# A change to a kernel

A Trainium2 kernel in Tile for eight cores. Each change is traced through the code before it is run; then its result is given, and at the end why.

## The inputs

From the reference program:

~~~python
kernel_name = 'mk_decoder_preln_d1_seqx_r4_f9f6ab'
~~~

The reference program's inputs, by name, type and shape, before any split over the cores:

~~~text
x: bfloat16 [8, 256, 256]
ctx_1024: bfloat16 [8, 256, 256]
L0_attn_Wq: bfloat16 [256, 256]
L0_attn_bq: bfloat16 [256]
L0_attn_Wk: bfloat16 [256, 256]
L0_attn_bk: bfloat16 [256]
L0_attn_Wv: bfloat16 [256, 256]
L0_attn_bv: bfloat16 [256]
L0_attn_Wo: bfloat16 [256, 256]
L0_attn_bo: bfloat16 [256]
L0_xattn_Wq: bfloat16 [256, 256]
L0_xattn_Wk: bfloat16 [256, 256]
L0_xattn_Wv: bfloat16 [256, 256]
L0_xattn_Wfc: bfloat16 [256, 256]
L0_ffn_gamma: bfloat16 [256]
L0_ffn_beta: bfloat16 [256]
L0_ffn_Wg: bfloat16 [8, 256]
L0_ffn_W1: bfloat16 [8, 256, 1024]
L0_ffn_b1: bfloat16 [8, 1024]
L0_ffn_W2: bfloat16 [8, 1024, 256]
L0_ffn_b2: bfloat16 [8, 256]
~~~

## The kernel

This version passes the check below. Lines that stand in the diff are not repeated here, as marked.

~~~python
import numpy as np
import ml_dtypes
from concourse import bass, mybir
F32 = mybir.dt.float32
BF = mybir.dt.bfloat16
I32 = mybir.dt.int32
U32 = mybir.dt.uint32
AF = mybir.ActivationFunctionType
OP = mybir.AluOpType
AX = mybir.AxisListType
ET = mybir.EngineType
P = 128
EPS = 1e-5
W = 256
def input_shard_spec():
    ax = ("core_a", "core_b", "hbm")
    return {"x": (ax, None, None), "ctx_1024": (ax, None, None)}
def kernel(tc, ins, outs):
    nc = tc.nc
    with (
        tc.sbuf_pool(name="sb", bufs=1) as sb,
        tc.sbuf_pool(name="rot", bufs=4) as rot,
        tc.psum_pool(name="ps", bufs=6) as ps,
    ):
        body(tc, nc, ins, outs[0], sb, rot, ps)
def body(tc, nc, ins, out, sb, rot, ps):
    V, S, G, T, SY = nc.vector, nc.scalar, nc.gpsimd, nc.tensor, nc.sync
    g = lambda n: ins["L0_" + n]
    cb_ = np.zeros((P, 392), np.float32)
    cb_[:, 0:128] = np.eye(128)
    cb_[:, 128:256] = np.kron(np.eye(8), np.ones((16, 16)))
    cb_[:, 256:264] = np.kron(np.eye(8), np.ones((16, 1)))
    cb_[:, 264:392] = np.triu(np.ones((128, 128)), 1)
    cdram = nc.inline_tensor(cb_.astype(ml_dtypes.bfloat16), name="consts_bf")
    iodram = nc.inline_tensor(np.tile(np.arange(1, W + 1), (P, 1)).astype(ml_dtypes.bfloat16), name="consts_io")
    def bank(dt=F32, shape=None):
        return ps.tile(shape or [P, 512], dt, name="bank", tag="bank")
    def ld(eng, name, shape, src, dt=BF):
        t = sb.tile(shape, dt, name=name)
        eng.dma_start(out=t[:], in_=src)
        return t
    nat = lambda ap: ap.rearrange("(t p) d -> p t d", p=P)
    row = lambda ap: ap.rearrange("(o d) -> o d", o=1)
    S.preload_act_table_set("natural_log_exp_and_others")
    with tc.manual_schedule():
        xs = ld(SY, "xs", [P, 2, 256], nat(ins["x"][0, :, :]))
        cst = ld(S, "cst", [P, 392], cdram[:, :])
        ident, ltri = cst[:, 0:128], cst[:, 264:392]
        wk_n = ld(SY, "wk_n", [P, 2, 256], nat(g("attn_Wk")[:, :]))
        wq_n = ld(SY, "wq_n", [P, 2, 256], nat(g("attn_Wq")[:, :]))
        wv_n = ld(SY, "wv_n", [P, 2, 256], nat(g("attn_Wv")[:, :]))
        cx = ld(SY, "cx", [P, 2, 256], nat(ins["ctx_1024"][0, :, :]))
        wo_n = ld(SY, "wo_n", [P, 2, 256], nat(g("attn_Wo")[:, :]))
        wkv = sb.tile([P, 2, 2, 256], BF, name="wkv")
        SY.dma_start(out=wkv[:, :, 0, :], in_=nat(g("xattn_Wk")[:, :]))
        SY.dma_start(out=wkv[:, :, 1, :], in_=nat(g("xattn_Wv")[:, :]))
        qm = sb.tile([P, 2, 2, 256], BF, name="qm")
        SY.dma_start(out=qm[:, :, 0, :], in_=nat(g("xattn_Wq")[:, :]))
        wfc = sb.tile([P, 2, 264], BF, name="wfc")
        SY.dma_start(out=wfc[:, :, 0:256], in_=nat(g("xattn_Wfc")[:, :]))
        iota = ld(SY, "iota", [P, W], iodram[:, :])
        ones = sb.tile([P, 512], BF, name="ones")
        V.memset(ones[:, 0:256], 1.0)
        brow = sb.tile([P, 4, 256], BF, name="brow")
        V.memset(brow[:], 0.0)
        V.memset(ones[:, 256:512], 1.0)
        vin = sb.tile([P, 256], BF, name="vin")
# ... lines 68 to 82 stand in the diff
            SY.dma_start(out=w1[e][:], in_=g("ffn_W1")[e, :, :].rearrange("(k p) f -> p k f", p=P))
# ... lines 84 to 91 stand in the diff
            t = sb.tile([P, 1], F32, name=name)
            V.memset(t[:], float(val))
            return t[:]
        LN16 = float(0.5 * np.log(65536.0))
        c_eps, c_eps10, c_ln16, c_den = cb("c_eps", EPS), cb("c_eps10", 1e-10 / 1.00001), cb("c_ln16", LN16), cb("c_den", 1e-6)
        def warm(n):
            pw = bank()
            for _ in range(n):
                T.matmul(pw[:], ones[:, 0:P], ones[:], start=True, stop=True)
        def transp(src, ts=(0, 1), pt=None):
            pt = pt or bank(BF, [P, 2, 256])
            for t in ts:
                for k in range(2):
                    T.transpose(pt[:, k, t * P:(t + 1) * P], src[:, t, k * P:(k + 1) * P], ident)
            return pt
        def rsq(dst, src, bias, tag):
            l = rot.tile(list(src.shape), F32, name="l", tag="rsq" + tag)
            S.activation(l[:], src, AF.Ln, bias=bias)
# ... lines 110 to 119 stand in the diff
            V.bn_stats(st[:], xs[:, t, :])
            sts.append(st)
# ... lines 122 to 127 stand in the diff
        S.copy(wkT[:], pt[:])
        pt = transp(wq_n)
# ... lines 130 to 185 stand in the diff
        bet = cols[:, :, 9]
# ... lines 187 to 200 stand in the diff
            for j, r in ((0, vs), (1, None)):
                for t in range(2):
                    rhs = ones[:, 0:P] if r is None else r[:, t, m * P:(m + 1) * P]
                    T.matmul(pz[:, m, j, :], ks[:, t, m * P:(m + 1) * P], rhs, start=(t == 0), stop=(t == 1))
# ... lines 205 to 213 stand in the diff
            junk = rot.tile([P, 256], F32, name="junk")
            S.activation(junk[:], pc[t][:, 0:256], AF.Square, accum_out=nk[:, t:t + 1])
        vvs = []
        for t in range(2):
            vv = rot.tile([P, 256], F32, name="vv")
            S.copy(vv[:], pc[t][:, 256:512])
# ... lines 220 to 229 stand in the diff
        for m in range(2):
            pn = bank(F32, [P, 2, 256])
            for j in (1, 0):
                T.matmul(pn[:, j, :], kvm[:, m, j, :], qT[:, m, :], start=True, stop=True)
# ... lines 234 to 269 stand in the diff
            px = bank()
# ... lines 271 to 288 stand in the diff
        nq = sb.tile([P, 2], F32, name="nq")
        rn = sb.tile([P, 2], F32, name="rn")
        s2 = sb.tile([P, 2], F32, name="s2")
        lg = T2("lg", 8, F32)
        r0 = T2("r0", 8, F32)
        pos_ = []
        for t in range(2):
            po = bank()
            tt = slice(t * P, (t + 1) * P)
            for c in range(2):
                T.matmul(po[:], xT[:, c, tt], qm[:, c, :, :].rearrange("p a b -> p (a b)"), start=(c == 0), stop=(c == 1))
            pos_.append(po)
        for c in range(2):
            V.tensor_tensor(xsq[:, c, :], xT[:, c, :], xT[:, c, :], OP.mult)
# ... lines 303 to 308 stand in the diff
            for j in range(2):
                for k in range(2):
                    T.matmul(pr[:, t, 0:8], cT[:, k, tt], gT[:, j, k, :], start=(j + k == 0), stop=False)
            for j in range(2):
                for k in range(2):
# ... lines 314 to 360 stand in the diff
            V.max(mx[:, t, :], lg[:, t, :])
        for t in range(2):
            V.max_index(ix[:, t, :], mx[:, t, :], lg[:, t, :])
        io8b = io8[:].unsqueeze(1).to_broadcast([P, 2, 8])
# ... lines 365 to 386 stand in the diff
        def load_counts(key):
            eng, et = engs[key]
            k1, kw, k2 = eng.to_reg(1), eng.to_reg(W), eng.to_reg(2)
            _, cnt = nc.values_load_multi_w_load_instructions(ci[0:1, :], engines=[et], min_val=1, max_val=256, skip_runtime_bounds_check_because=WHY)
            for e in range(8):
                r1[key, e], r2[key, e] = eng.shape_register(e), eng.shape_register(8 + e)
            u = [(k1, k1)] * 3
            for e in range(0, 8, 2):
                eng.move_shape(
                    [r1[key, e], r2[key, e], r1[key, e + 1], r2[key, e + 1]],
                    [s for c in (cnt[e], cnt[e + 1]) for s in ([(k1, c)] + u, [(k1, c), (kw, k2)] + u[:2])],
                )
        def d1(ap, key, e):
            return ap.shape_from_register(r1[key, e])
        def d2(ap, key, e):
            return ap.shape_from_register(r2[key, e])
        ye = [T2(f"ye{i}", W) for i in range(2)]
        for y in ye:
            G.memset(y[:], 0.0)
        fsel = sb.tile([P, 8, W], BF, name="fsel")
        G.tensor_copy(fsel[:], ident[:, 0:8].unsqueeze(2).to_broadcast([P, 8, W]))
        acc = ps.tile([P, 2, 256], F32, name="acc", tag="acc", bufs=1)
        def onehot(e):
            pm_ = rot.tile([P, 2, W], BF, name="pm", bufs=3)
            for t in range(2):
                V.tensor_scalar(pm_[:, t, :], iota[:], pos[:, t, e:e + 1], None, OP.is_equal)
            return pm_
        def gather_mm(e, pm_):
            px = bank(F32, [P, 2, W])
            for k in range(2):
                for t in range(2):
                    T.matmul(d1(px[:, k, :], "pe", e), z[:, t, k * P:(k + 1) * P], d1(pm_[:, t, :], "pe", e), start=(t == 0), stop=(t == 1))
            return px
        def gather_ev(e, px):
            xg = rot.tile([P, 2, W], BF, name="xg", bufs=2)
# ... lines 422 to 440 stand in the diff
                ph = bank(F32, [P, 2, W])
                T.matmul(d2(ph[:], "pe", e), b1t[:, e, :], d2(fsel[:, 2 * b:2 * b + 2, :], "pe", e), start=True, stop=False, skip_group_check=True)
                for j in range(2):
                    f = 2 * b + j
                    for k in range(2):
                        T.matmul(d1(ph[:, j, :], "pe", e), w1[e][:, k, f * P:(f + 1) * P], d1(xg[:, k, :], "pe", e), start=False, stop=(k == 1), skip_group_check=True)
                S.activation(d2(hh[:, 2 * b:2 * b + 2, :], "act", e), d2(ph[:], "act", e), AF.Gelu_apprx_tanh)
            return hh
        def l2(e, hh):
            py = bank(F32, [P, 2, W])
            for d in range(2):
# ... lines 452 to 538 stand in the diff
    every = sb.tile([P, 8, 512], BF, name="every")
    with tc.collective(replica_groups=[list(range(8))], shared_outs=[every[:]], sems=1) as cc:
        (recv,) = cc.sems
        cc.remote_dma_broadcast_einops(every[:], fin[:].rearrange("p t d -> p (t d)"), remote_sem=recv, repeat="R p f -> S p R f")
        cc.wait_inc(recv, 16, acquire=[every[:]])
    for b in range(8):
        SY.dma_start(out=out[b, :, :].rearrange("(t p) d -> p t d", p=P), in_=every[:, b, :].rearrange("p (t d) -> p t d", t=2))
~~~

## The check

Each version is built for the chip and then run in the instruction-level simulator with its race detector on. The run must end, and the outputs must be finite and agree with the reference within bounds. A version can fail by a data race, a semaphore race, a deadlock, NaN or inf, wrong values, a read of memory that it has not written, or a refusal by the build. The simulator fills memory that was never written with NaN and refuses most reads of bytes that still belong to an earlier tile. Tile gives a tile its slot at its first write; tiles of one tag take their slots in the order in which the code first writes them, while other ready work may be reordered; a deadlock over slots is found when the kernel is built. The race detector takes semaphore waits and drains, with what follows from them, as order. Queue order serves between TensorE's matmuls and transposes, except in the row-tile case below; on another engine it does not order a compute instruction's write after an earlier compute instruction's read, whatever the distance. It also counts as data races, when nothing orders them, two engines on one PSUM bank and 32-partition quadrant, reads included; two matmuls from different row tiles of one tiling mode into one bank and quadrant; and two Pool instructions in which different Q7 cores both read or both write the same 16 partitions, the cores being counted from each operand's start partition. A wait on an engine's compute instruction covers its earlier compute instructions. Most reads of SBUF or PSUM bytes last written under another tensor's name are refused, padding included.

## Change 1, to the kernel above

~~~diff
--- before.py
+++ after.py
@@ -68,15 +68,21 @@
         V.memset(vin[:], 0.0)
         b2n = sb.tile([P, 256], BF, name="b2n")
         V.memset(b2n[:], 0.0)
-        for i, n in enumerate(["attn_bk", "attn_bq", "attn_bv", "attn_bo"]):
+        b1t = sb.tile([P, 8, P], BF, name="b1t")
+        def brow_ld(i, n):
             G.dma_start(out=brow[0:1, i, :], in_=row(g(n)[:]))
+        brow_ld(0, "attn_bk")
         G.dma_start(out=vin[0:8, :], in_=g("ffn_Wg")[:, :])
         G.dma_start(out=vin[8:9, :], in_=row(g("ffn_gamma")[:]))
         G.dma_start(out=vin[9:10, :], in_=row(g("ffn_beta")[:]))
-        b1t = sb.tile([P, 8, P], BF, name="b1t")
+        brow_ld(2, "attn_bv")
+        brow_ld(1, "attn_bq")
+        brow_ld(3, "attn_bo")
         V.memset(b1t[:], 0.0)
+        G.dma_start(out=b2n[0:8, :], in_=g("ffn_b2")[:, :])
         G.dma_start(out=b1t[0:8, :, :], in_=g("ffn_b1")[:, :].rearrange("e (k f) -> k e f", f=P))
-        G.dma_start(out=b2n[0:8, :], in_=g("ffn_b2")[:, :])
+        boc = sb.tile([P, 256], BF, name="boc")
+        G.memset(boc[:], 0.0)
         w1 = [sb.tile([P, 2, 1024], BF, name=f"w1_{e}") for e in range(8)]
         w2 = [sb.tile([P, 8, 256], BF, name=f"w2_{e}") for e in range(8)]
         for e in range(8):
@@ -84,8 +90,6 @@
             SY.dma_start(out=w2[e][:], in_=g("ffn_W2")[e, :, :].rearrange("(k p) d -> p k d", p=P))
         onef = sb.tile([P, P], F32, name="onef")
         V.memset(onef[:], 1.0)
-        boc = sb.tile([P, 256], BF, name="boc")
-        V.memset(boc[:], 0.0)
         gate = sb.tile([P, 2, P], BF, name="gate")
         V.memset(gate[:], 0.0)
         def cb(name, val):
@@ -110,10 +114,11 @@
             S.activation(dst, l[:], AF.Exp, scale=-0.5)
         def T2(name, w=256, dt=BF):
             return sb.tile([P, 2, w], dt, name=name)
-        warm(6)
+        warm(5)
         mv = sb.tile([P, 2, 2], F32, name="mv")
         rstd = sb.tile([P, 2], F32, name="rstd")
-        h, hT, xc = T2("h"), T2("hT"), T2("xc")
+        h, xc = T2("h"), T2("xc")
+        hT = sb.tile([P, 2, 2, P], BF, name="hT")
         sts = []
         for t in range(2):
             st = rot.tile([P, 6], F32, name="st")
@@ -122,6 +127,8 @@
         for t in range(2):
             V.bn_aggr(mv[:, t, :], sts[t][:])
         rsq(rstd[:], mv[:, :, 1], c_eps, "a")
+        for t in range(2):
+            V.tensor_scalar(xc[:, t, :], xs[:, t, :], mv[:, t, 0:1], None, OP.subtract)
         wkT, wqT, wvT, woT, wocT = T2("wkT"), T2("wqT"), T2("wvT"), T2("woT"), T2("wocT")
         wfT, wxqT, cT = T2("wfT"), T2("wxqT"), T2("cT")
         pt = transp(wk_n)
@@ -130,56 +137,18 @@
         S.copy(wqT[:], pt[:])
         for t in range(2):
             V.tensor_scalar(h[:, t, :], xs[:, t, :], mv[:, t, 0:1], rstd[:, t:t + 1], OP.subtract, OP.mult)
-        ph_ = bank(BF, [P, 2, 256])
-        for t in range(2):
-            transp(h, (t,), ph_)
-            V.tensor_copy(hT[:, :, t * P:(t + 1) * P], ph_[:, :, t * P:(t + 1) * P])
-        pt = transp(wv_n)
-        S.copy(wvT[:], pt[:])
-        pt = transp(cx)
-        S.copy(cT[:], pt[:])
-        ks, vs, qT = T2("ks"), T2("vs"), T2("qT")
-        pk = [bank() for _ in range(2)]
-        pq = bank(F32, [P, 2, 256])
-        o1 = ones[:, 0:P]
-        for j, wT in ((0, wkT), (1, wvT)):
-            for t in range(2):
-                dst = pk[t][:, j * 256:(j + 1) * 256]
-                T.matmul(dst, o1, brow[:, 2 * j, :], start=True, stop=False)
-                for k in range(2):
-                    T.matmul(dst, hT[:, k, t * P:(t + 1) * P], wT[:, k, :], start=False, stop=(k == 1))
-        for m in range(2):
-            T.matmul(pq[:, m, :], brow[:, 1, m * P:(m + 1) * P], ones[:, 0:256], start=True, stop=False)
-            for k in range(2):
-                T.matmul(pq[:, m, :], wqT[:, k, m * P:(m + 1) * P], hT[:, k, :], start=False, stop=(k == 1))
-        e_ = T2("phi_e", dt=F32)
-        m_ = T2("phi_m", dt=F32)
-        for t in range(2):
-            V.tensor_scalar(m_[:, t, :], pk[t][:, 0:256], 0.0, None, OP.min)
-            S.activation(e_[:, t, :], m_[:, t, :], AF.Exp)
-        for t in range(2):
-            S.copy(vs[:, t, :], pk[t][:, 256:512])
-        eq, rq = T2("eq", dt=F32), T2("rq", dt=F32)
-        S.activation(rq[:], pq[:], AF.Relu, scale=-1.0)
-        S.activation(eq[:], rq[:], AF.Exp, scale=-1.0)
-        for t in range(2):
-            V.scalar_tensor_tensor(ks[:, t, :], pk[t][:, 0:256], 1.0, e_[:, t, :], OP.add, OP.max)
-        pto = transp(wo_n)
+        for t in range(2):
+            ph_ = bank(BF, [P, 2, P])
+            for k in range(2):
+                T.transpose(ph_[:, k, :], h[:, t, k * P:(k + 1) * P], ident)
+            V.tensor_copy(hT[:, t, :, :], ph_[:])
         small = ps.tile([P, 256], F32, name="small", tag="small", bufs=1)
         for k in range(2):
-            for c in range(2):
-                T.matmul(small[:, k:k + 1], wo_n[:, c, k * P:(k + 1) * P], ones[:, 0:1], start=(c == 0), stop=(c == 1))
-        for k in range(2):
             T.matmul(small[:, 16 + k * 10:26 + k * 10], vin[:, k * P:(k + 1) * P], ident[:, 0:10], start=True, stop=True)
-        pc = [bank() for _ in range(2)]
-        for t in range(2):
-            for k in range(2):
-                T.matmul(pc[t][:], cT[:, k, t * P:(t + 1) * P], wkv[:, k, :, :].rearrange("p a b -> p (a b)"), start=(k == 0), stop=(k == 1))
+        ptv = transp(wv_n)
         cols = sb.tile([P, 2, 10], F32, name="cols")
         V.tensor_copy(cols[:], small[:, 16:36].rearrange("p (k e) -> p k e", k=2))
-        wom = sb.tile([P, 2], F32, name="wom")
-        V.tensor_scalar(wom[:], small[:, 0:2], 1.0 / 256, None, OP.mult)
-        V.tensor_copy(woT[:], pto[:])
+        V.tensor_copy(wvT[:], ptv[:])
         gam = sb.tile([P, 2], F32, name="gam")
         gb = sb.tile([P, 2, 16], F32, name="gb")
         G.tensor_scalar(gam[:], cols[:, :, 8], float(1.00001 ** -0.5), None, OP.mult)
@@ -187,14 +156,59 @@
         for k in range(2):
             G.tensor_scalar(gb[:, k, 0:8], cols[:, k, 0:8], gam[:, k:k + 1], None, OP.mult)
             G.tensor_scalar(gb[:, k, 8:16], cols[:, k, 0:8], cols[:, k, 9:10], None, OP.mult)
-        for t in range(2):
-            G.tensor_scalar(xc[:, t, :], xs[:, t, :], mv[:, t, 0:1], None, OP.subtract)
-        bom = sb.tile([1, 8], F32, name="bom")
-        V.bn_stats(bom[:, 0:6], brow[0:1, 3, :])
-        V.bn_aggr(bom[:, 6:8], bom[:, 0:6])
-        V.tensor_scalar(boc[0:1, :], brow[0:1, 3, :], bom[:, 6:7], None, OP.subtract)
-        io8 = sb.tile([P, 8], F32, name="io8")
-        V.tensor_scalar(io8[:], iota[:, 0:8], -1.0, None, OP.add)
+        ks, vs, qT = T2("ks"), T2("vs"), T2("qT")
+        o1 = ones[:, 0:P]
+        pk = []
+        for t in range(2):
+            pk.append(bank())
+            for k in range(2):
+                T.matmul(pk[t][:, 0:256], hT[:, t, k, :], wkT[:, k, :], start=(k == 0), stop=False)
+            T.matmul(pk[t][:, 0:256], o1, brow[:, 0, :], start=False, stop=True)
+        ptc = transp(cx)
+        S.copy(cT[:], ptc[:])
+        pv = bank(F32, [P, 2, 256])
+        for t in range(2):
+            for k in range(2):
+                T.matmul(pv[:, t, :], hT[:, t, k, :], wvT[:, k, :], start=(k == 0), stop=False)
+            T.matmul(pv[:, t, :], o1, brow[:, 2, :], start=False, stop=True)
+        pq = bank(F32, [P, 2, 256])
+        for m in range(2):
+            for k in range(2):
+                T.matmul(pq[:, m, :], wqT[:, k, m * P:(m + 1) * P], hT[:, :, k, :], start=(k == 0), stop=False)
+            T.matmul(pq[:, m, :], brow[:, 1, m * P:(m + 1) * P], ones[:, 0:256], start=False, stop=True)
+        e_ = T2("phi_e", dt=F32)
+        m_ = T2("phi_m", dt=F32)
+        for t in range(2):
+            V.tensor_scalar(m_[:, t, :], pk[t][:, 0:256], 0.0, None, OP.min)
+            S.activation(e_[:, t, :], m_[:, t, :], AF.Exp)
+        eq, rq = T2("eq", dt=F32), T2("rq", dt=F32)
+        S.copy(vs[:], pv[:])
+        S.activation(rq[:], pq[:], AF.Relu, scale=-1.0)
+        S.activation(eq[:], rq[:], AF.Exp, scale=-1.0)
+        for t in range(2):
+            V.scalar_tensor_tensor(ks[:, t, :], pk[t][:, 0:256], 1.0, e_[:, t, :], OP.add, OP.max)
+        pto = transp(wo_n)
+        for k in range(2):
+            for c in range(2):
+                T.matmul(small[:, k:k + 1], wo_n[:, c, k * P:(k + 1) * P], ones[:, 0:1], start=(c == 0), stop=(c == 1))
+        pc = [bank() for _ in range(2)]
+        for t in range(2):
+            for k in range(2):
+                T.matmul(pc[t][:], cT[:, k, t * P:(t + 1) * P], wkv[:, k, :, :].rearrange("p a b -> p (a b)"), start=(k == 0), stop=(k == 1))
+        wom = sb.tile([P, 2], F32, name="wom")
+        V.tensor_copy(woT[:], pto[:])
+        V.tensor_scalar(wom[:], small[:, 0:2], 1.0 / 256, None, OP.mult)
+        bom = sb.tile([1, 1], F32, name="bom")
+        junkb = sb.tile([1, 256], F32, name="junkb")
+        V.scalar_tensor_tensor(junkb[:], brow[0:1, 3, :], 1.0 / 256, ones[0:1, 0:256], OP.mult, OP.mult, accum_out=bom[:])
+        for k in range(2):
+            G.tensor_scalar(wocT[:, k, :], woT[:, k, :], wom[:, k:k + 1], None, OP.subtract)
+        G.tensor_scalar(boc[0:1, :], brow[0:1, 3, :], bom[:], None, OP.subtract)
+        for k in range(2):
+            T.matmul(small[:, 48:64], onef[:], gb[:, k, :], start=(k == 0), stop=(k == 1))
+        gsb = sb.tile([P, 16], F32, name="gsb")
+        V.tensor_copy(gsb[:], small[:, 48:64])
+        cbias = gsb[:, 8:16]
         kvm = sb.tile([P, 2, 2, P], BF, name="kvm")
         pz = bank(F32, [P, 2, 2, P])
         for m in range(2):
@@ -205,9 +219,6 @@
         mask = cst[:, 128:256].unsqueeze(1).to_broadcast([P, 2, P])
         for m in range(2):
             V.tensor_tensor(kvm[:, m, :, :], pz[:, m, :, :], mask, OP.mult)
-        for k in range(2):
-            T.matmul(small[:, 48:64], onef[:], gb[:, k, :], start=(k == 0), stop=(k == 1))
-        ptf = transp(wfc[:, :, 0:256])
         nk = sb.tile([P, 2], F32, name="nk")
         rk = sb.tile([P, 2], BF, name="rk")
         for t in range(2):
@@ -220,10 +231,10 @@
             vvs.append(vv)
         for m in range(2):
             V.scalar_tensor_tensor(qT[:, m, :], pq[:, m, :], 1.0, eq[:, m, :], OP.add, OP.max)
-        gsb = sb.tile([P, 16], F32, name="gsb")
-        V.tensor_copy(gsb[:], small[:, 48:64])
-        cbias = gsb[:, 8:16]
         V.tensor_scalar(nk[:], nk[:], 1e-24, None, OP.max)
+        S.activation(nk[:], nk[:], AF.Ln, scale=65536.0)
+        S.activation(rk[:], nk[:], AF.Exp, scale=-0.5, bias=c_ln16)
+        ptf = transp(wfc[:, :, 0:256])
         oT = T2("oT")
         ld_, rd = T2("ld_", dt=F32), T2("rd", dt=F32)
         pns = []
@@ -234,36 +245,38 @@
             pns.append(pn)
         for m in range(2):
             S.activation(ld_[:, m, :], pns[m][:, 1, :], AF.Ln, bias=c_den)
+        for m in range(2):
             S.activation(rd[:, m, :], ld_[:, m, :], AF.Exp, scale=-1.0)
-        S.activation(nk[:], nk[:], AF.Ln, scale=65536.0)
-        S.activation(rk[:], nk[:], AF.Exp, scale=-0.5, bias=c_ln16)
-        for k in range(2):
-            G.tensor_scalar(wocT[:, k, :], woT[:, k, :], wom[:, k:k + 1], None, OP.subtract)
+        prod = T2("prod")
+        for t in range(2):
+            V.tensor_tensor(prod[:, t, :], pc[t][:, 0:256], vvs[t][:], OP.mult)
+        for m in range(2):
+            for t in range(2):
+                T.matmul(small[:, 96 + m:97 + m], prod[:, t, m * P:(m + 1) * P], rk[:, t:t + 1], start=(t == 0), stop=(t == 1))
+        ptx = transp(qm[:, :, 0, :])
         gcen = sb.tile([P, 2, 8], F32, name="gcen")
         gT = sb.tile([P, 2, 2, 8], BF, name="gT")
-        V.tensor_copy(wfT[:], ptf[:])
         for k in range(2):
             V.scalar_tensor_tensor(gcen[:, k, :], gsb[:, 0:8], -1.0 / 256, gb[:, k, 0:8], OP.mult, OP.add)
+        V.tensor_copy(wfT[:], ptf[:])
         V.tensor_copy(gT[:, 0, :, :], gcen[:])
+        kvc = sb.tile([P, 2], F32, name="kvc")
+        V.tensor_copy(kvc[:], small[:, 96:98])
         V.tensor_tensor(gT[:, 1, :, :], gcen[:], gT[:, 0, :, :], OP.subtract)
-        prod = T2("prod")
-        for t in range(2):
-            V.tensor_tensor(prod[:, t, :], pc[t][:, 0:256], vvs[t][:], OP.mult)
-        for m in range(2):
-            V.tensor_tensor(oT[:, m, :], pns[m][:, 0, :], rd[:, m, :], OP.mult)
-        for m in range(2):
-            for t in range(2):
-                T.matmul(small[:, 96 + m:97 + m], prod[:, t, m * P:(m + 1) * P], rk[:, t:t + 1], start=(t == 0), stop=(t == 1))
+        for m in range(2):
+            V.tensor_scalar(wxqT[:, m, :], ptx[:, m, :], kvc[:, m:m + 1], None, OP.mult)
         for m in range(2):
             for j in range(2):
                 for k in range(2):
                     T.matmul(small[:, 64 + m * 8:72 + m * 8], wfT[:, k, m * P:(m + 1) * P], gT[:, j, k, :], start=(j + k == 0), stop=(j + k == 2))
-        ptx = transp(qm[:, :, 0, :])
-        kvc = sb.tile([P, 2], F32, name="kvc")
-        V.tensor_copy(kvc[:], small[:, 96:98])
+        for m in range(2):
+            V.tensor_tensor(oT[:, m, :], pns[m][:, 0, :], rd[:, m, :], OP.mult)
         V.tensor_copy(wfc[:, :, 256:264], small[:, 64:80].rearrange("p (m e) -> p m e", m=2))
-        V.tensor_scalar(wxqT[:, 0, :], ptx[:, 0, :], kvc[:, 0:1], None, OP.mult)
-        S.mul(wxqT[:, 1, :], ptx[:, 1, :], kvc[:, 1:2])
+        pa = ps.tile([P, 2, 256], F32, name="pa", tag="acc", bufs=1)
+        for t in range(2):
+            T.matmul(pa[:, t, :], ident, xs[:, t, :], start=(t == 0), stop=False, skip_group_check=True)
+            T.matmul(pa[:, t, :], ident, cx[:, t, :], start=False, stop=False, skip_group_check=True)
+            T.matmul(pa[:, t, :], o1, brow[:, 3, :], start=False, stop=False, skip_group_check=True)
         xT, xsq = T2("x1cT"), T2("xsq")
         pxs = []
         for c in range(2):
@@ -271,18 +284,26 @@
             for t in range(2):
                 T.matmul(px[:, t * P:(t + 1) * P], xc[:, t, c * P:(c + 1) * P], ident, start=(t == 0), stop=False, skip_group_check=True)
             T.matmul(px[:, 0:256], boc[:, c * P:(c + 1) * P], ones[:, 0:256], start=False, stop=False, skip_group_check=True)
-            for m in range(2):
-                T.matmul(px[:, 0:256], wocT[:, m, c * P:(c + 1) * P], oT[:, m, :], start=False, stop=(m == 1), skip_group_check=True)
             pxs.append(px)
+        for m in range(2):
+            for c in range(2):
+                T.matmul(pxs[c][:, 0:256], wocT[:, m, c * P:(c + 1) * P], oT[:, m, :], start=False, stop=(m == 1), skip_group_check=True)
         V.tensor_copy(xT[:, 0, :], pxs[0][:, 0:256])
         S.copy(xT[:, 1, :], pxs[1][:, 0:256])
         mg = sb.tile([P, 2, 8], BF, name="mg")
+        pms = []
         for c in range(2):
-            pm = bank()
+            pm_ = bank()
             for m in range(2):
-                T.matmul(pm[:, 0:264], wxqT[:, m, c * P:(c + 1) * P], wfc[:, m, :], start=(m == 0), stop=(m == 1))
-            S.copy(qm[:, c, 1, :], pm[:, 0:256])
-            V.tensor_copy(mg[:, c, :], pm[:, 256:264])
+                T.matmul(pm_[:, 0:264], wxqT[:, m, c * P:(c + 1) * P], wfc[:, m, :], start=(m == 0), stop=(m == 1))
+            pms.append(pm_)
+        S.copy(qm[:, 0, 1, :], pms[0][:, 0:256])
+        V.tensor_copy(qm[:, 1, 1, :], pms[1][:, 0:256])
+        for c in range(2):
+            V.tensor_copy(mg[:, c, :], pms[c][:, 256:264])
+        for t in range(2):
+            for m in range(2):
+                T.matmul(pa[:, t, :], oT[:, m, t * P:(t + 1) * P], woT[:, m, :], start=False, stop=(m == 1), skip_group_check=True)
         x2 = T2("x2", dt=F32)
         z = T2("z")
         mv2 = sb.tile([P, 2, 2], F32, name="mv2")
@@ -303,6 +324,15 @@
         for t in range(2):
             for c in range(2):
                 T.matmul(small[:, 104 + t:105 + t], xsq[:, c, t * P:(t + 1) * P], ones[:, 0:1], start=(c == 0), stop=(c == 1))
+        y1 = T2("y1", dt=F32)
+        ve1 = sb.tile([P, 2], F32, name="ve1")
+        iv1 = sb.tile([P, 2], F32, name="iv1")
+        lb1 = sb.tile([P, 2], F32, name="lb1")
+        V.tensor_copy(y1[:], pa[:])
+        V.tensor_scalar(ve1[:], small[:, 104:106], 1.0 / 256, EPS, OP.mult, OP.add)
+        V.reciprocal(iv1[:], ve1[:])
+        S.activation(lb1[:], ve1[:], AF.Ln)
+        V.tensor_scalar(lb1[:], lb1[:], -0.5, LN16, OP.mult, OP.add)
         pr = small[:, 112:144].rearrange("p (t e) -> p t e", t=2)
         for t in range(2):
             tt = slice(t * P, (t + 1) * P)
@@ -314,47 +344,31 @@
                     T.matmul(pr[:, t, 0:8], xT[:, k, tt], gT[:, j, k, :], start=False, stop=(j + k == 2))
             for k in range(2):
                 T.matmul(pr[:, t, 8:16], xT[:, k, tt], mg[:, k, :], start=(k == 0), stop=(k == 1))
-        pa = ps.tile([P, 2, 256], F32, name="pa", tag="acc", bufs=1)
-        for t in range(2):
-            T.matmul(pa[:, t, :], ident, xs[:, t, :], start=(t == 0), stop=False, skip_group_check=True)
-            T.matmul(pa[:, t, :], ident, cx[:, t, :], start=False, stop=False, skip_group_check=True)
-            T.matmul(pa[:, t, :], o1, brow[:, 3, :], start=False, stop=False, skip_group_check=True)
-            for m in range(2):
-                T.matmul(pa[:, t, :], oT[:, m, t * P:(t + 1) * P], woT[:, m, :], start=False, stop=(m == 1), skip_group_check=True)
         for t in range(2):
             junk = rot.tile([P, 256], F32, name="junk")
             S.activation(junk[:], pos_[t][:, 0:256], AF.Square, accum_out=nq[:, t:t + 1])
-        y1 = T2("y1", dt=F32)
-        ve1 = sb.tile([P, 2], F32, name="ve1")
-        iv1 = sb.tile([P, 2], F32, name="iv1")
-        lb1 = sb.tile([P, 2], F32, name="lb1")
-        V.tensor_scalar(ve1[:], small[:, 104:106], 1.0 / 256, EPS, OP.mult, OP.add)
-        V.reciprocal(iv1[:], ve1[:])
-        S.activation(lb1[:], ve1[:], AF.Ln)
+        for t in range(2):
+            V.tensor_scalar(nq[:, t:t + 1], nq[:, t:t + 1], iv1[:, t:t + 1], 1e-24, OP.mult, OP.max)
+            S.activation(rn[:, t:t + 1], nq[:, t:t + 1], AF.Ln, scale=65536.0)
+            S.activation(rn[:, t:t + 1], rn[:, t:t + 1], AF.Exp, scale=-0.5, bias=lb1[:, t:t + 1])
         V.tensor_copy(r0[:], pr[:, :, 0:8])
-        V.tensor_copy(y1[:], pa[:])
-        V.tensor_scalar(lb1[:], lb1[:], -0.5, LN16, OP.mult, OP.add)
-        V.tensor_tensor(nq[:], nq[:], iv1[:], OP.mult)
-        V.tensor_scalar(nq[:], nq[:], 1e-24, None, OP.max)
-        S.activation(rn[:], nq[:], AF.Ln, scale=65536.0)
-        for t in range(2):
-            S.activation(rn[:, t:t + 1], rn[:, t:t + 1], AF.Exp, scale=-0.5, bias=lb1[:, t:t + 1])
         sts = []
         for t in range(2):
             V.scalar_tensor_tensor(x2[:, t, :], pos_[t][:, 256:512], rn[:, t:t + 1], y1[:, t, :], OP.mult, OP.add)
+        for t in range(2):
             st = rot.tile([P, 6], F32, name="st")
             V.bn_stats(st[:], x2[:, t, :])
             sts.append(st)
-        warm(8)
+        warm(6)
         for t in range(2):
             V.bn_aggr(mv2[:, t, :], sts[t][:])
         rsq(s2[:], mv2[:, :, 1], c_eps10, "b")
-        s3 = sb.tile([P, 2], F32, name="s3")
-        rsq(s3[:], mv2[:, :, 1], c_eps, "c")
         for t in range(2):
             V.scalar_tensor_tensor(r0[:, t, :], pr[:, t, 8:16], rn[:, t:t + 1], r0[:, t, :], OP.mult, OP.add)
         mx = T2("mx", 8, F32)
         ix = T2("ix", 8, U32)
+        io8 = sb.tile([P, 8], F32, name="io8")
+        V.tensor_scalar(io8[:], iota[:, 0:8], -1.0, None, OP.add)
         for t in range(2):
             V.scalar_tensor_tensor(lg[:, t, :], r0[:, t, :], s2[:, t:t + 1], cbias, OP.mult, OP.add)
         for t in range(2):
@@ -365,22 +379,26 @@
         oh = sb.tile([P, 2, 2, 8], F32, name="oh")
         for j in range(2):
             V.tensor_tensor(oh[:, j, :, :], io8b, ix[:, :, j:j + 1].to_broadcast([P, 2, 8]), OP.is_equal)
-        sel = T2("sel", 8)
-        V.tensor_tensor(sel[:], oh[:, 0, :, :], oh[:, 1, :, :], OP.add)
-        pp = small[:, 160:192]
+        cs = T2("cs", 24)
+        sel = cs[:, :, 16:24]
+        V.tensor_tensor(sel, oh[:, 0, :, :], oh[:, 1, :, :], OP.add)
+        pp = small[:, 160:208]
         T.matmul(pp[:, 0:8], ltri, sel[:, 0, :], start=True, stop=True)
         T.matmul(pp[:, 8:16], ltri, sel[:, 1, :], start=True, stop=False)
         T.matmul(pp[:, 8:16], ones[:, 0:P], sel[:, 0, :], start=False, stop=True)
         for t in range(2):
             T.matmul(pp[:, 16:24], ones[:, 0:P], sel[:, t, :], start=(t == 0), stop=(t == 1))
+        s3 = sb.tile([P, 2], F32, name="s3")
         nm = sb.tile([P, 2], F32, name="nm")
         V.tensor_scalar(nm[:], mx[:, :, 0], -1.0, None, OP.mult)
         for t in range(2):
             V.tensor_scalar(z[:, t, :], x2[:, t, :], mv2[:, t, 0:1], s2[:, t:t + 1], OP.subtract, OP.mult)
         pos = T2("pos", 8, F32)
-        V.scalar_tensor_tensor(pos[:], pp[:, 0:16].rearrange("p (t e) -> p t e", t=2), 1.0, sel[:], OP.add, OP.mult)
+        V.scalar_tensor_tensor(pos[:], pp[:, 0:16].rearrange("p (t e) -> p t e", t=2), 1.0, sel, OP.add, OP.mult)
         ci = sb.tile([1, 8], I32, name="ci")
-        V.tensor_scalar(ci[0:1, :], pp[0:1, 16:24], 1.0, None, OP.max)
+        ci2 = sb.tile([1, 8], I32, name="ci2")
+        V.tensor_scalar(ci[0:1, 0:8], pp[0:1, 16:24], 1.0, None, OP.max)
+        rsq(s3[:], mv2[:, :, 1], c_eps, "c")
         WHY = "sums of 0/1 selections of this core's 256 tokens"
         engs = {"pe": (T, ET.PE), "act": (S, ET.Activation), "dve": (V, ET.DVE)}
         r1, r2 = {}, {}
@@ -422,19 +440,6 @@
             for k in range(2):
                 V.tensor_scalar(d1(xg[:, k, :], "dve", e), d1(px[:, k, :], "dve", e), gam[:, k:k + 1], bet[:, k:k + 1], OP.mult, OP.add)
             return xg
-        def scat_w(e):
-            pw = rot.tile([P, 2, W], BF, name="pw", bufs=2)
-            for t in range(2):
-                V.tensor_scalar(pw[:, t, :], iota[:], pos[:, t, e:e + 1], gatef[:, t, e:e + 1], OP.is_equal, OP.mult)
-            return pw
-        def scat_t(e, pw):
-            pt = bank(BF, [P, 2, 2, P])
-            for j in range(2):
-                for t in range(2):
-                    T.transpose(pt[:, j, t, :], pw[:, t, j * P:(j + 1) * P], ident)
-            gs_ = rot.tile([P, 2, 2, P], BF, name="gs_", bufs=3)
-            S.copy(gs_[:], pt[:])
-            return gs_
         def l1(e, xg):
             hh = rot.tile([P, 8, W], BF, name="hh", bufs=2)
             for b in range(4):
@@ -452,87 +457,123 @@
                 for f in range(8):
                     T.matmul(d1(py[:, d, :], "pe", e), w2[e][:, f, d * P:(d + 1) * P], d1(hh[:, f, :], "pe", e), start=(f == 0), stop=(f == 7))
             V.tensor_copy(d2(ye[e % 2][:], "dve", e), d2(py[:], "dve", e))
-        def back_t(e):
-            pt = bank(BF, [P, 2, 256])
-            for j in range(2):
-                for d in range(2):
-                    T.transpose(pt[:, j, d * P:(d + 1) * P], ye[e % 2][:, d, j * P:(j + 1) * P], ident)
-            return pt
-        def back_ev(pt):
-            ys = rot.tile([P, 2, 256], BF, name="ys", bufs=2)
-            V.tensor_copy(ys[:], pt[:])
-            return ys
-        def back_mm(e, ys, gs_):
-            for t in range(2):
-                for j in range(2):
-                    T.matmul(acc[:, t, :], gs_[:, j, t, :], ys[:, j, :], start=False, stop=(e == 7 and j == 1), skip_group_check=True)
-        pm = [None] * 8
-        pw = [None] * 8
-        pm[0] = onehot(0)
+        yT = sb.tile([P, 2, 512 + W], BF, name="yT")
+        ys = sb.tile([P, 4, 256], BF, name="ys")
+        GT = sb.tile([P, 4, 2, P], BF, name="GT")
         ex = T2("ex", 8, F32)
         ssum = sb.tile([P, 2], F32, name="ssum")
         dn = sb.tile([P, 2], F32, name="dn")
         gt = sb.tile([P, 2, 2], F32, name="gt")
         gatef = T2("gatef", 8, F32)
+        gT2 = sb.tile([P, 2, P], BF, name="gT2")
+        posc = sb.tile([P, 2, 2, 2], F32, name="posc")
+        pw = [T2(f"pw{i}", W) for i in range(2)]
+        res = T2("res", dt=F32)
+        a3 = sb.tile([P, 2], F32, name="a3")
+        c3 = sb.tile([P, 2], F32, name="c3")
+        def gates_a():
+            V.scalar_tensor_tensor(dn[:], ssum[:], 1e-9, ex[:, :, 1], OP.mult, OP.add)
+            V.tensor_tensor_scan(cs[:, 0, 1:9], ones[:, 0:8], cs[:, 0, 16:24], 0.0, OP.mult, OP.add)
+            V.tensor_scalar(dn[:], dn[:], 1.0, None, OP.add)
+            V.tensor_tensor_scan(cs[:, 1, 1:9], ones[:, 0:8], cs[:, 1, 16:24], 0.0, OP.mult, OP.add)
+            V.reciprocal(gt[:, 0, :], dn[:])
+            for t in range(2):
+                T.matmul(pp[:, 24:32], ones[:, 0:P], cs[:, t, 0:8], start=(t == 0), stop=(t == 1))
+            V.tensor_tensor(gt[:, 1, :], gt[:, 0, :], ex[:, :, 1], OP.mult)
+            for t in range(2):
+                V.tensor_scalar(gatef[:, t, :], oh[:, 0, t, :], gt[:, 0, t:t + 1], None, OP.mult)
+            for t in range(2):
+                V.scalar_tensor_tensor(gate[:, t, 0:8], oh[:, 1, t, :], gt[:, 1, t:t + 1], gatef[:, t, :], OP.mult, OP.add)
+            V.tensor_copy(ci2[0:1, :], pp[0:1, 24:32])
+        def gates_b():
+            offs = sb.tile([P, 8], F32, name="offs")
+            V.tensor_copy(offs[:], pp[:, 24:32])
+            pq2 = T2("pq2", 8, F32)
+            pr2 = sb.tile([P, 2, 2, 8], F32, name="pr2")
+            V.tensor_tensor(pq2[:], pos[:], offs[:].unsqueeze(1).to_broadcast([P, 2, 8]), OP.add)
+            for j in range(2):
+                V.tensor_tensor(pr2[:, j, :, :], pq2[:], oh[:, j, :, :], OP.mult)
+            V.tensor_reduce(posc[:, 0, :, :], pr2[:], AX.X, OP.add)
+            V.tensor_scalar(posc[:, 1, :, :], posc[:, 0, :, :], -256.0, None, OP.add)
+        def scat(i):
+            for t in range(2):
+                tmp = rot.tile([P, 2, W], BF, name="ptmp", bufs=2)
+                for j in range(2):
+                    V.tensor_scalar(tmp[:, j, :], iota[:], posc[:, i, j, t:t + 1], gt[:, j, t:t + 1], OP.is_equal, OP.mult)
+                G.tensor_tensor(pw[i][:, t, :], tmp[:, 0, :], tmp[:, 1, :], OP.add)
+        def scat_t(i):
+            pt = bank(BF, [P, 2, 2, P])
+            for j in range(2):
+                for t in range(2):
+                    T.transpose(pt[:, j, t, :], pw[i][:, t, j * P:(j + 1) * P], ident)
+            S.copy(GT[:, 2 * i:2 * i + 2, :, :], pt[:])
+        def place(e):
+            V.tensor_copy(yT[:, :, bass.ds(off[e], W)], ye[e % 2][:])
+        def back(i):
+            pt = bank(BF, [P, 2, 256])
+            for j in range(2):
+                for d in range(2):
+                    T.transpose(pt[:, j, d * P:(d + 1) * P], yT[:, d, (2 * i + j) * P:(2 * i + j + 1) * P], ident)
+            V.tensor_copy(ys[:, 2 * i:2 * i + 2, :], pt[:])
+            return pt
+        def back_mm(i):
+            for t in range(2):
+                for j in range(2 * i, 2 * i + 2):
+                    T.matmul(acc[:, t, :], GT[:, j, t, :], ys[:, j, :], start=False, stop=(j == 3), skip_group_check=True)
+        pm = [None] * 8
+        pm[0] = onehot(0)
+        V.memset(cs[:, :, 0:1], 0.0)
         for t in range(2):
             S.activation(ex[:, t, :], mx[:, t, :], AF.Exp, bias=nm[:, t:t + 1], accum_out=ssum[:, t:t + 1])
+        S.preload_act_table_set("gelu_apprx_tanh_and_others")
         load_counts("pe")
         px = gather_mm(0, pm[0])
         load_counts("dve")
+        load_counts("act")
         xg = gather_ev(0, px)
-        load_counts("act")
         pm[1] = onehot(1)
         px = gather_mm(1, pm[1])
         xgn = gather_ev(1, px)
-        V.scalar_tensor_tensor(dn[:], ssum[:], 1e-9, ex[:, :, 1], OP.mult, OP.add)
-        V.tensor_scalar(dn[:], dn[:], 1.0, None, OP.add)
-        V.reciprocal(gt[:, 0, :], dn[:])
-        V.tensor_tensor(gt[:, 1, :], gt[:, 0, :], ex[:, :, 1], OP.mult)
-        for t in range(2):
-            V.tensor_scalar(gatef[:, t, :], oh[:, 0, t, :], gt[:, 0, t:t + 1], None, OP.mult)
-            V.scalar_tensor_tensor(gatef[:, t, :], oh[:, 1, t, :], gt[:, 1, t:t + 1], gatef[:, t, :], OP.mult, OP.add)
-        pw[0] = scat_w(0)
-        V.tensor_copy(gate[:, :, 0:8], gatef[:])
-        pm[2] = onehot(2)
-        res = T2("res", dt=F32)
-        a3 = sb.tile([P, 2], F32, name="a3")
-        c3 = sb.tile([P, 2], F32, name="c3")
-        gT2 = sb.tile([P, 2, P], BF, name="gT2")
-        gs_ = [None] * 8
-        ysl = [None] * 8
         for e in range(8):
             if 1 <= e < 7:
                 px = gather_mm(e + 1, pm[e + 1])
-            if e > 0:
-                pt = back_t(e - 1)
             hh = l1(e, xg)
             if e > 0:
                 if e < 7:
                     xgn = gather_ev(e + 1, px)
-                ysl[e - 1] = back_ev(pt)
-            else:
+                place(e - 1)
+            if e == 0:
+                gates_a()
+                pm[2] = onehot(2)
+                _, off = nc.values_load_multi_w_load_instructions(ci2[0:1, :], engines=[ET.DVE], min_val=0, max_val=512, skip_runtime_bounds_check_because=WHY)
+            elif e < 6:
+                pm[e + 2] = onehot(e + 2)
+            if e == 1:
+                gates_b()
                 for t in range(2):
                     T.matmul(small[:, t * P:(t + 1) * P], gate[:, t, :], ident, start=True, stop=True)
                 V.tensor_copy(gT2[:], small[:].rearrange("p (t c) -> p t c", t=2))
                 V.tensor_scalar(a3[:], s3[:], 1.0, None, OP.add)
                 V.tensor_tensor(c3[:], s3[:], mv2[:, :, 0], OP.mult)
+            if e == 2:
+                for t in range(2):
+                    T.matmul(acc[:, t, :], gT2[:, t, :], b2n[:], start=(t == 0), stop=False, skip_group_check=True)
+            if e in (2, 3):
+                scat(e - 2)
+            if e == 3:
                 for t in range(2):
                     G.tensor_scalar(res[:, t, :], x2[:, t, :], a3[:, t:t + 1], c3[:, t:t + 1], OP.mult, OP.subtract)
-            gs_[e] = scat_t(e, pw[e])
-            if e == 0:
-                for t in range(2):
-                    T.matmul(acc[:, t, :], gT2[:, t, :], b2n[:], start=(t == 0), stop=False, skip_group_check=True)
-            else:
-                back_mm(e - 1, ysl[e - 1], gs_[e - 1])
-            if e < 7:
-                pw[e + 1] = scat_w(e + 1)
-            if 2 <= e + 2 < 8 and pm[e + 2] is None:
-                pm[e + 2] = onehot(e + 2)
+            if e in (4, 5):
+                scat_t(e - 4)
+            if e == 7:
+                back(0)
             l2(e, hh)
+            if e == 7:
+                back_mm(0)
             xg = xgn
-        pt = back_t(7)
-        ysl[7] = back_ev(pt)
-        back_mm(7, ysl[7], gs_[7])
+        place(7)
+        back(1)
+        back_mm(1)
         fin = T2("fin")
         for t in range(2):
             V.tensor_tensor(fin[:, t, :], acc[:, t, :], res[:, t, :], OP.add)
~~~

### Trace

1. Inventory, in diff order.
 - Pool DMAs of `brow`, `b2n` and `b1t` are reordered, and the `boc` memset moves to Pool.
 - `warm(6)` becomes `warm(5)`, and `xc` moves from Pool to Vector.
 - `hT` becomes `[P,2(t),2(k),P]`, with one bank per t for its transposes.
 - k, v and q projections: v gets its own bank `pv`, and the biases come last. `bom` now comes from an `accum_out`.
 - `pa` (tag "acc") starts earlier; `px` and `pms` accumulate in another order.
 - `sel` becomes columns 16:24 of `cs`, and `pp` grows to `small[:,160:208]`. `ci2` is new.
 - Per-expert scatter is replaced by packing into `yT` (768 columns) at `off[e]`, then `GT`, `ys` and two `back` passes.

2. Projection layout. `T.transpose(ph_[:, k, :], h[:, t, k*P:...])` feeds `hT[:, t, :, :]`. The stationary `hT[:, t, k, :]` is features by tokens, as needed. For q the moving operand is `hT[:, :, k, :]`, 2x128 = 256 columns, against `pq[:, m, :]` of 256. The count and the order (t, then token) agree. The operand is three-dimensional against a two-dimensional output; each later dim is a step along the partition, which the hardware pattern can express. Whether the builder compares ranks is not printed, so a small refusal risk stays.

3. Accumulation flags. `pk[t]` and `pv[:, t, :]` run k=0 with start, k=1, then bias with stop. In `pv`, t=1's start clears the bank's bits only after t=0's group has closed. In `pa`, only t=0's first matmul has `start=True`; t=1's columns then have clear bits and overwrite. The Trainium skill's PSUM page gives that as a valid idiom for disjoint columns. The `oT` matmuls later add with start=False, and each `px` bank is likewise started once. In `small`, the groups at 0:2, 48:64, 64:80, 96:98, 104:106 and 112:144 each close before the next start.

4. Bank slots: 6 for "bank", one "small", one "acc", 8 in all. In order: warm, wk, wq, ph_0, ph_1, ptv fill six. pk0, pk1, ptc, pv, pq, pto follow, each reusing a bank whose reader is already emitted. At `pc` the banks with later readers are pq and pto; pk was read by the `ks` op and pv by `S.copy(vs...)`, both above. At `pns`: pc0, pc1, ptf, pn0, pn1 make five. Does `ptx` as the sixth block? `prod` is emitted before it, and with five held it takes the sixth slot, so it fits even before pc is freed. `pxs` comes after `oT`. In the loop, one `px` is held during four `ph` banks, each drained inline. `acc` first writes at e=2, after `V.tensor_copy(y1[:], pa[:])`, so its single slot turns over. No cycle appears.

5. Prefix. `cs[:, :, 0:1]` is memset to 0, and the scan state = 1*state + sel writes columns 1..8. `cs[:, t, 0:8]` is then the exclusive prefix over experts, values 0..2, exact in bf16. Columns 9:16 are never written; does anything read them? Reads are 0:8 and 16:24 only. The two-t matmul with ones puts expert offsets on every partition in `pp[:,24:32]`. They are copied to `ci2` in `gates_a` and to `offs` in `gates_b`, and only then do the e=1 gate transposes overwrite `small`. Those copies come first in program order, and Tile tracks the dependency.

6. `place`. Writes go to `[off[e], off[e]+256)`, with off at most 512, so the end is at most 768, the tile's width. The counts c sum to 512, each at most 256. Example of 64 each: place(0) writes 0..255, place(1) 64..319, place(6) 384..639, place(7) 448..703. Each later place replaces the stale tail of the one before. With a zero count, the dummy column (count forced to 1) sits at off[e] = off[e+1] and is replaced by the next; for expert 7 it sits at 512, unread.

7. Is `back(0)`, emitted at e=7 before place(7), too early? off[7] = 512 - c7 >= 256, so place(7) cannot touch columns 0..255. Those are final once place(6) is done, and place(6) stands above it in that iteration. Coverage of 256..511: steps between offsets are at most 256 and off[7]+256 >= 512, so there is no gap and no NaN. `ye` is memset over its full width, so its tail is initialised too.

8. Register timing. `off` is loaded at e=0 after `ci2` is written; the first `place(0)` is at e=1 on Vector, the engine that loaded it. bf16 at an odd column is element-aligned, which the Trainium skill's SBUF page accepts.

9. Slots of the sorted order. `pos` is 1-based, so `pos+offs` runs 1..512; `oh` picks each choice's expert and the reduce over 8 gives `posc[:,0,j,t]`, with -256 for half 1. `iota` runs 1..256. The two one-hots scaled by `gt[:, j, t]` add into `pw[i]` on Pool, SBUF only. `GT[:, 2i+j, t, :]` is slots by tokens, `ys[:, 2i+j, :]` slots by d, so `back_mm` contracts over slots. `acc` was started at e=2 with the b2 term, before e=7.

10. Rotation. `pm` has 3 buffers: pm0 and pm1 before the loop, pm2 at e=0, pm3..pm7 at e=1..5, each made one trip before its `gather_mm`; pm3 reuses pm0, long read. `xg` uses two: xg2 at e=1 follows l1(0). `ptmp` frees as Pool adds. Space grows by a few KiB only.

11. Smaller items. `gate[:, t, 0:8]` is written before the e=1 matmul. `boc` is memset and row 0 rewritten, both from partition 0 on Pool. `rn` per t equals the former formula. `s3` uses Ln/Exp before the gelu preload; only Gelu and copies are printed after it on ScalarE. `bom` sums brow/256 if `accum_out` adds; the Trainium skill does not say which fold this instruction uses.

12. Weighing. No race, slot cycle or unwritten read was found. The riskiest new access is `back(0)` ahead of `place(7)`, closed by off[7] >= 256 and by `place(e - 1)` standing above it. What remains is builder acceptance of the q operand's rank, the table-set name and `accum_out`. The forecast is a pass.

Verdict before the run: it passes the check (chance of passing: 77 in 100).

### Result

The version passed the check.

## Why change 1 passed

A near version read memory that it had not written, or went out of bounds:

~~~text
concourse.bass_interp.WorkerFailure: Worker process crashed during simulation: 1 (exit code 1), 2 (exit code 1), 3 (exit code 1), 4 (exit code 1), 5 (exit code 1), 6 (exit code 1), 7 (exit code 1), 8 (exit code 1)
Worker 1 raised RuntimeError: Attempt to read data for sbuf tensor boc_183 (id: 39) accessed memory that's partially uninitialized
(The other workers' errors are in this exception's `raised`, and on stderr.)
~~~

From that version to this one:

~~~diff
--- before.py
+++ after.py
@@ -82,4 +82,6 @@
         G.dma_start(out=b2n[0:8, :], in_=g("ffn_b2")[:, :])
         G.dma_start(out=b1t[0:8, :, :], in_=g("ffn_b1")[:, :].rearrange("e (k f) -> k e f", f=P))
+        boc = sb.tile([P, 256], BF, name="boc")
+        G.memset(boc[:], 0.0)
         w1 = [sb.tile([P, 2, 1024], BF, name=f"w1_{e}") for e in range(8)]
         w2 = [sb.tile([P, 8, 256], BF, name=f"w2_{e}") for e in range(8)]
@@ -89,5 +91,4 @@
         onef = sb.tile([P, P], F32, name="onef")
         V.memset(onef[:], 1.0)
-        boc = sb.tile([P, 256], BF, name="boc")
         gate = sb.tile([P, 2, P], BF, name="gate")
         V.memset(gate[:], 0.0)
@@ -395,5 +396,6 @@
         pos = T2("pos", 8, F32)
         V.scalar_tensor_tensor(pos[:], pp[:, 0:16].rearrange("p (t e) -> p t e", t=2), 1.0, sel, OP.add, OP.mult)
-        ci = sb.tile([1, 16], I32, name="ci")
+        ci = sb.tile([1, 8], I32, name="ci")
+        ci2 = sb.tile([1, 8], I32, name="ci2")
         V.tensor_scalar(ci[0:1, 0:8], pp[0:1, 16:24], 1.0, None, OP.max)
         rsq(s3[:], mv2[:, :, 1], c_eps, "c")
@@ -483,5 +485,5 @@
             for t in range(2):
                 V.scalar_tensor_tensor(gate[:, t, 0:8], oh[:, 1, t, :], gt[:, 1, t:t + 1], gatef[:, t, :], OP.mult, OP.add)
-            V.tensor_copy(ci[0:1, 8:16], pp[0:1, 24:32])
+            V.tensor_copy(ci2[0:1, :], pp[0:1, 24:32])
         def gates_b():
             offs = sb.tile([P, 8], F32, name="offs")
@@ -544,5 +546,5 @@
                 gates_a()
                 pm[2] = onehot(2)
-                _, off = nc.values_load_multi_w_load_instructions(ci[0:1, 8:16], engines=[ET.DVE], min_val=0, max_val=512, skip_runtime_bounds_check_because=WHY)
+                _, off = nc.values_load_multi_w_load_instructions(ci2[0:1, :], engines=[ET.DVE], min_val=0, max_val=512, skip_runtime_bounds_check_because=WHY)
             elif e < 6:
                 pm[e + 2] = onehot(e + 2)
~~~

The deciding rule comes from the check's own text, echoed by the message: most reads of SBUF or PSUM bytes that were not last written under that tensor's name are refused.

`T.matmul(px[:, 0:256], boc[:, c * P:(c + 1) * P], ones[:, 0:256], ...)` takes all 128 partitions of `boc` as its stationary operand. `G.tensor_scalar(boc[0:1, :], ...)` writes partition 0 only. The other 127 rows depend on `G.memset(boc[:], 0.0)`, which stands before that row write. The zeros also matter for the value: `ones` holds 1.0 on every partition, so a nonzero row would be added into every token.

The near version had `boc = sb.tile([P, 256], BF, name="boc")` after `onef` and no memset. Its message, `sbuf tensor boc_183 ... accessed memory that's partially uninitialized`, fits one written row out of 128. The message does not name the reading instruction; that matmul is the likely one. The kernel before the change was protected by `V.memset(boc[:], 0.0)`.

Elsewhere, `back(0)` stands before `place(7)`. It reads columns 0..255 of `yT`, while `off[7]` = 512 − c7 is at least 256.

On a chip. No chip run of this version is shown, and a pass in the simulator leaves that open.

The trace in hindsight. The forecast was right. One inventory line is false, and nothing turned on it: step 1 says that `px` and `pms` accumulate in another order, but within each bank the matmuls keep their order. For `px` only the interleaving of the two banks changed, and for `pms` only the copies out moved, one of them from ScalarE to Vector. Step 11 decided it, closing `boc` with "memset and row 0 rewritten", but it did not say that the matmul reads all 128 partitions, which is why the memset matters; step 12 ranked `back(0)` as riskier. Recounted and holding: `off[7]` at least 256, the end of `yT` at 768, eight PSUM slots, and a net growth of about 5 KiB (12 KiB added, 7 KiB removed). The doubts left open in steps 2 and 12 (the rank of the q operand, the table-set name, the acceptance of `accum_out`) rested on builder behaviour that is not printed; the pass settles them for the build and the simulator.

To carry over. When a change moves a tile's allocation or its memset, compare the partitions written with those a matmul contracts over: a one-row write into a tile read on 128 partitions still needs the zero fill.
